# A change to a kernel

A Trainium2 kernel in raw Bass. Each change is traced through the code before it is run; then its result is given, and at the end why.

## The inputs

From the reference program:

~~~python
kernel_name = 'mk_seq_preln_d2_jaxref_r8_1499e8'
~~~

The reference program's inputs, by name, type and shape:

~~~text
L0_attn_hidden_states: float32 [4, 1024, 128]
L0_attn_wq: float32 [128, 128]
L0_attn_bq: float32 [128]
L0_attn_wk: float32 [128, 128]
L0_attn_bk: float32 [128]
L0_attn_wv: float32 [128, 128]
L0_attn_bv: float32 [128]
L0_attn_wo: float32 [128, 128]
L0_attn_bo: float32 [128]
L0_attn_wfq: float32 [128, 128]
L0_attn_bfq: float32 [128]
L0_attn_wfg: float32 [128, 128]
L0_attn_bfg: float32 [128]
L0_attn_up: float32 [16, 1, 8]
L0_attn_uz: float32 [16, 1, 8]
L0_ffn_gate_w: float32 [64, 128]
L0_ffn_gate_b: float32 [64]
L0_ffn_w1: float32 [64, 88, 128]
L0_ffn_w2: float32 [64, 128, 88]
L0_ffn_w3: float32 [64, 88, 128]
L0_ffn_ws1: float32 [176, 128]
L0_ffn_ws2: float32 [128, 176]
L0_ffn_ws3: float32 [176, 128]
L1_attn_ln1_g: float32 [128]
L1_attn_ln1_b: float32 [128]
L1_attn_wq: float32 [128, 128]
L1_attn_wk: float32 [128, 128]
L1_attn_wv: float32 [128, 128]
L1_attn_wo: float32 [128, 128]
L1_attn_bo: float32 [128]
L1_attn_ln2_g: float32 [128]
L1_attn_ln2_b: float32 [128]
L1_attn_w_ff1: float32 [128, 512]
L1_attn_b_ff1: float32 [512]
L1_attn_w_ff2: float32 [512, 128]
L1_attn_b_ff2: float32 [128]
L1_attn_w_d: float32 [128, 128]
L1_attn_b_d: float32 [128]
L1_ffn_router_w: float32 [8, 128]
L1_ffn_gate_w: float32 [8, 128, 256]
L1_ffn_gate_b: float32 [8, 256]
L1_ffn_up_w: float32 [8, 128, 256]
L1_ffn_up_b: float32 [8, 256]
L1_ffn_down_w: float32 [8, 256, 128]
L1_ffn_down_b: float32 [8, 128]
~~~

## The kernel

This version passes the check below. Parts that the changes do not touch are left out, as marked.

~~~python
from contextlib import ExitStack, contextmanager
import concourse.bass as bass
from concourse import mybir
F32 = mybir.dt.float32
F32R = mybir.dt.float32r
BF16 = mybir.dt.bfloat16
I32 = mybir.dt.int32
U32 = mybir.dt.uint32
ALU = mybir.AluOpType
ACT = mybir.ActivationFunctionType
X_AXIS = mybir.AxisListType.X
P = 128
D = 128
B, S = 4, 1024
NT = B * S // P
TB = S // P
# ... lines 17 to 23 left out
LS = 2
# ... lines 25 to 45 left out
def project_batches(nc, t, sem, ps):
    ctx = ExitStack()
    with ctx:
# ... lines 49 to 66 left out
        X, tp, qraw, kraw, vtok, cohi, colo = (t[n] for n in ("X", "tp", "qraw", "kraw", "vtok", "cohi", "colo"))
# ... lines 68 to 82 left out
        def _(sp):
            def rows(b):
                sp.dma_start(X[:, b * TB:(b + 1) * TB, :],
# ... lines 86 to 129 left out
        def _(dve):
            def statistics(b):
                dve.wait_ge(rows_in[b], 16)
                s = Steps(dve, st_own, b * STAT_STEPS, alone=True)
                for i in range(b * TB, (b + 1) * TB):
                    s.done(dve.bn_stats(stats[:, i, :], X[:, i, :]))
# ... lines 136 to 142 left out
            def normalise(b):
# ... lines 144 to 146 left out
                for i in range(TB):
                    n = b * TB + i
                    last = dve.tensor_scalar(xn[:, b % 2, i, :], X[:, n, :], mv[:, n, 0:1], rstd[:, n:n + 1],
# ... lines 150 to 373 left out
    def __init__(self, events, after=None, b=None):
        self.events, self.after = sorted(events, key=lambda x: x[0]), after
# ... lines 376 to 398 left out
def attend(nc, t, sem, ps):
    ctx = ExitStack()
    with ctx:
# ... lines 402 to 428 left out
        def maxima(w, steps):
            lo = HS * (w - 1) - LEAD
            out = []
            for j in range(GH * HT * 2):
                k, r = divmod(j, 4)
                if k in steps:
                    out.append((lo + k + (0.1, 0.2, 0.6, 0.7)[r], "X", w,
# ... lines 436 to 464 left out
        for r in (first_ring, batch0, ring_of(1, False, False)):
            assert all(x[1] == "X" for x in r.events[-Ring.BANKS:])
# ... lines 467 to 523 left out
        def _(e):
            def event(b, ring, n):
# ... lines 526 to 538 left out
                elif kind == "X":
# ... lines 540 to 619 left out
        def _(dve):
# ... lines 621 to 631 left out
            def event(b, ring, n):
# ... lines 633 to 647 left out
                elif kind == "X":
# ... lines 649 to 662 left out
CH = 4
# ... lines 664 to 667 left out
N_TOK = B * S
# ... lines 669 to 707 left out
def project_and_gate(nc, t, sem, ps):
    ctx = ExitStack()
    with ctx:
# ... lines 711 to 727 left out
        X, att, mr, keys = t["X"], t["att"], t["mr"], t["keys"]
# ... lines 729 to 753 left out
        def _(pool):
            pool.wait_ge(loaded, LOADED)
            def bias(c):
                xc = X[:, of_chunk(c), :]
                pool.tensor_tensor(xc, xc, bo[:].unsqueeze(1).broadcast_to([P, CH, D]), ALU.add)\
# ... lines 759 to 905 left out
        def _(dve):
            Steps(dve, own).do(dve.memset(zero[:], 0.0))
            def add_projection(c):
                dve.wait_ge(proj, c + 1)
                dve.wait_ge(biased, c + 1)
                xc = X[:, of_chunk(c), :]
                dve.tensor_tensor(xc, xc, ps[6][:].rearrange("p (k d) -> p k d", k=CH),
                                  ALU.add).then_inc(added, 1)
            def statistics(c):
# ... lines 915 to 917 left out
                for i in tiles:
                    s.done(dve.bn_stats(stats[:, i, :], X[:, i, :]))
# ... lines 920 to 926 left out
            def normalise(c):
# ... lines 928 to 930 left out
                for k in range(CH):
                    i = c * CH + k
                    last = dve.tensor_scalar(xrow[:, c % XR, k, 0:D], X[:, i, :], mr[:, i, 0:1], mr[:, i, 1:2],
# ... lines 934 to 975 left out
            def finish(c):
                dve.wait_ge(down, c + 1)
                xc = X[:, of_chunk(c), :]
                dve.tensor_tensor(xc, xc, ps[6][:].rearrange("p (k d) -> p k d", k=CH),
# ... lines 980 to 1120 left out
def picked_rows(t, sb, sem):
    t["yk"] = [sb(f"yk{i}", [P, CH, K0 * D]) for i in range(EARLY_ROWS)]
    t["yk_in"] = [sem(f"p7_rows_loaded_{i}") for i in range(PICKED)]
def load_picked(sp, t, c):
    y = t["ybuf"].rearrange("(c k p s) d -> c p k (s d)", k=CH, p=P, s=K0)
    sp.dma_start(t["yk"][c % PICKED][:], y[c]).then_inc(t["yk_in"][c % PICKED], 16)
# ... lines 1127 to 1335 left out
def combine_and_attend(nc, t, sem, ps):
    ctx = ExitStack()
    with ctx:
# ... lines 1339 to 1346 left out
        t["yk"] += [sb(f"yk{i}", [P, CH, K0 * D]) for i in range(EARLY_ROWS, YB)]
        yk, ld = t["yk"], t["yk_in"]
# ... lines 1349 to 1362 left out
        X, XO, mr = t["X"], t["XO"], t["mr"]
# ... lines 1364 to 1388 left out
        def _(pool):
            def add_pairs(c):
                pool.wait_ge(ld[c % YB], 16 * (c // YB + 1))
                y = yk[c % YB]
# ... lines 1393 to 1398 left out
            for i in range(NC + 4):
                if there(i - 1):
                    c = i - 1
                    pool.wait_ge(xo_r, (c + 1) * CH)
                    xc = XO[:, tiles(c), :]
                    pool.tensor_tensor(xc, xc, bo[:].unsqueeze(1).broadcast_to([P, CH, D]), ALU.add)\
# ... lines 1405 to 1429 left out
        def _(e):
            e.wait_ge(ld8, LOADED)
            def sum_rows(c):
# ... lines 1433 to 1438 left out
                for s in range(n):
                    last = e.matmul(ps[0][:], t["ident"][:], yk[c % YB][:, :, s * D:(s + 1) * D],
# ... lines 1441 to 1516 left out
        def _(a):
            a.wait_ge(ld8, LOADED)
            def normalise(c, part):
                for k in part:
                    tile = c * CH + k
                    a.activation(XO[:, tile, :], X[:, tile, :], ACT.Identity,
                                 bias=shift[:, tile:tile + 1], scale=rv[:, 0, tile:tile + 1]).then_inc(xo_r, 1)
            def normalise_twice(c):
                a.wait_ge(rst, c + 1)
                for k in range(CH):
                    tile = c * CH + k
                    last = a.activation(h[:, c % 2, k, :], X[:, tile, :], ACT.Identity,
# ... lines 1529 to 1579 left out
        def _(dve):
            dve.wait_ge(ld8, LOADED)
            def add_rows(c):
                dve.wait_ge(summed, c + 1)
                xc = X[:, tiles(c), :]
                dve.tensor_tensor(xc, xc, ps[0][:].rearrange("p (k d) -> p k d", k=CH),
                                  ALU.add).then_inc(xs, 1)
                dve.wait_ge(xs, c + 1)
                for k in range(CH):
                    dve.bn_stats(stats[:, c * CH + k, :], X[:, c * CH + k, :]).then_inc(stat, 1)
# ... lines 1590 to 1634 left out
            def add(b):
                dve.wait_ge(projected, b + 1)
                dve.wait_ge(biased, (b + 1) * CB)
                for c in range(CB):
                    xc = XO[:, b * TB + c * CH:b * TB + (c + 1) * CH, :]
                    dve.tensor_tensor(xc, xc, ps[6 + c][:].rearrange("p (k d) -> p k d", k=CH),
# ... lines 1641 to 1691 left out
def feed_and_experts(nc, t, sem, ps):
    ctx = ExitStack()
    with ctx:
# ... lines 1695 to 1699 left out
        CPS, LIST = NC // LS, N_TOK // LS
# ... lines 1701 to 1704 left out
        rw, before, ones, slot0, tok2, tilenum, fills, biases, ld10 = (t["w10"][n] for n in (
            "rw", "before", "ones", "slot0", "tok2", "tilenum", "fills", "biases", "loaded"))
        LOADED10 = 16 * len(t["w10"]["transfers"])
        w_high, w_low, w_down = (t["w7"][n] for n in ("high", "low", "down"))
        X, XO, mr = t["X"], t["XO"], t["mr"]
# ... lines 1710 to 1726 left out
        whose, base, begin = sb("whose7", [P, TPS]), sb("base7", [P, LS, TPS]), sb("begin7", [P, TPS])
        whose_i, begin_i = sb("whose7i", [P, LS, TPS], I32), sb("begin7i", [P, LS, TPS], I32)
        b_high, b_low = (sb(n, [P, BROW * E1 // P], F32R) for n in ("bias_high", "bias_low"))
        brow = sb("brow", [P, BROW * E1], F32R)
        one2 = sb("one2", [P, P], F32R)
        mx, ex, den, pw = sb("mx7", [P, NT]), sb("ex7", [P, NT, E1]), sb("den7", [P, NT]), sb("pw7", [P, 2, NT])
        xg = sb("xg7", [P, XB, SLOT])
        xh, xl = sb("xh7", [P, 2, P], F32R), sb("xl7", [P, 2, P], F32R)
        sil, hid, hidT = (sb(n, [P, 2, F1]) for n in ("sil7", "hid7", "hidT7"))
        yo, dest = sb("yo7", [P, YB, D]), sb("dest7", [P, 2 * YB], I32)
        nrm, turned, hts, f1, gl, xoturned, xots, d1, xs, stat, own, rst, xb_r = (
            sem("p9_" + n) for n in (
                "normed", "turned", "turned_copied", "ff1_done", "gelu_done", "xo_turned", "xo_copied",
                "product_done", "x_added", "stats", "dve_steps", "rstd_ready", "x_biased"))
        rep_r, cbm, cb_r, begun, w2turned, w2ts, wfdm, wfd_r = (sem("p9_" + n) for n in (
            "bf2_spread", "bias_product", "bias_ready", "begun", "w2_turned", "w2_copied", "w2d_product",
            "w2d_ready"))
        rown, rturned, rts, lgm, ranked, pown, kown = (sem("p10_" + n) for n in (
            "row_normed", "row_turned", "row_copied", "logits", "ranked", "pick_steps", "key_steps"))
        scat = [sem(f"p10_rows_out_{i}") for i in range(RB)]
        counted, town, exd, wown, bsplit, brow_in, one_r = (sem("p10_" + n) for n in (
            "counted", "table_steps", "exp_done", "weight_steps", "bias_split", "bias_rows_in",
            "ones_ready"))
        xld = [sem(f"p11_tile_in_{i}") for i in range(XB)]
        yout = [sem(f"p11_tile_out_{i}") for i in range(YB)]
        xturned, xhs, xls, up, sl, hd, hturned, hTs, dn, yo_r, dest_r = (sem("p11_" + n) for n in (
            "turned", "high", "low", "up_done", "silu_done", "hidden_ready", "hidden_turned", "hidden_copied",
            "down_done", "y_ready", "dest_ready"))
        yld = [sem(f"p12_pairs_in_{i}") for i in range(4)]
        first_r, both_r, st = (sem("p12_" + n) for n in ("first_added", "both_added", "stored"))
        late_r, scaled = sem("p12_late_added"), sem("p12_late_scaled")
        assert LS == 2 and CPS == 4
        late_in = [sem(f"p12_late_pairs_in_{i}") for i in range(4)]
        block = ctx.enter_context(nc.Block())
        PICK_STEPS, KEY_STEPS, TABLE_STEPS, MEAN_STEPS = 4 + 2 * CH, 6 + CH, 14, CH + 1
        pairs = t["ypair"].rearrange("(c k p s) d -> c p k (s d)", k=CH, p=P, s=2)
        out = t["out"].rearrange("b (n k p) d -> (b n) p k d", k=CH, p=P)
        yk = XO[:].rearrange("p (b k) d -> p b (k d)", b=4).rearrange("p b (k d) -> p b k d", k=CH)
        OUT_ROWS = 16 * 2 * CH
        ALL_TILES = LS * TPS
        used = lambda n, of, i: (n - i + of - 1) // of
        row_bank = lambda c: ps[6] if c <= FIRST_LATE else ps[1]
        rank_bank = lambda c: ps[2] if c < FIRST_LATE else ps[1]
        @block.sync
        def _(sp):
            for s in t["spent7"]:
                sp.sem_clear(s)
            sp.wait_ge(bsplit, 2)
            sp.wait_ge(one_r, 4)
            for i, part in enumerate((b_high, b_low)):
                sp.dma_start(f32(brow[i:i + 1, :]).rearrange("a (p n) -> a p n", p=P), f32(part[:]))\
                    .then_inc(brow_in, 16)
            def load_tile(s, j):
                n = s * TPS + j
                at = sp.value_load(begin_i[0:1, s, j:j + 1], min_val=0, max_val=SLOT_ROWS - P)
                if n >= XB:
                    sp.wait_ge(xturned, n - XB + 1)
                    sp.wait_ge(dest_r, n - XB + 1)
                sp.dma_start(xg[:, n % XB, :], t["slots"][bass.ds(at, P), :]).then_inc(xld[n % XB], 16)
            def result_in(c):
                if c % CPS == 0:
                    for i in range(YB):
                        sp.wait_ge(yout[i], 16 * used((c // CPS + 1) * TPS, YB, i))
                if c < CPS:
                    sp.dma_start(yk[:, c % 4, :, :], pairs[c]).then_inc(yld[c % 4], 16)
                else:
                    for p, part_in in ((0, yld[c % 4]), (1, late_in[c % 4])):
                        sp.dma_start(yk[:, c % 4, p * 2:p * 2 + 2, :], pairs[c, :, p * 2:p * 2 + 2, :])\
                            .then_inc(part_in, 16)
            for s in range(LS):
                for i in range(RB):
                    sp.wait_ge(scat[i], OUT_ROWS * ((s + 1) * CPS // RB))
                sp.wait_ge(town, (s + 1) * TABLE_STEPS)
                for j in range(TPS):
                    if s and j >= TPS - 20 and (j - TPS + 20) % 5 == 0:
                        result_in((s - 1) * CPS + (j - TPS + 20) // 5)
                    load_tile(s, j)
            for c in range(CPS):
                sp.wait_ge(both_r, (c + 1) * CH)
                sp.dma_start(out[c], X[:, c * CH:(c + 1) * CH, :]).then_inc(st, 16)
# ... lines 1807 to 1813 stand in the diff
        def _(pool):
            pool.memset(f32(one2[:]), 0.0).then_inc(one_r, 1)
            pool.memset(f32(brow[:]), 0.0).then_inc(one_r, 1)
            pool.memset(total[:], 0.0).then_inc(one_r, 1)
            pool.wait_ge(one_r, 3)
            pool.memset(f32(one2[0:2, :]), 1.0).then_inc(one_r, 1)
            pool.wait_ge(cb_r, 1)
            for c in range(NC):
                cs = slice(c * CH, (c + 1) * CH)
                pool.tensor_tensor(X[:, cs, :], X[:, cs, :], cb[:].unsqueeze(1).broadcast_to([P, CH, D]),
                                   ALU.add).then_inc(xb_r, 1)
            def rstd(c):
                v = mr[:, c * CH:(c + 1) * CH, 1]
                pool.wait_ge(own, (c + 1) * MEAN_STEPS)
                pool.tensor_tensor(v, v, t["neg_half"][:, 0:CH], ALU.pow).then_inc(rst, 1)
            def send(c, k, a):
                if (k, a) == (0, 0):
                    pool.wait_ge(kown, (c + 1) * KEY_STEPS)
                    stand_alone(pool)
                pool.indirect_dma_start(
                    out=t["slots"],
                    out_offset=bass.IndirectOffsetOnAxis(ap=slot[:, c * CH + k, a:a + 1], axis=0),
                    in_=rows[:, c % RB, k, :], in_offset=None).then_inc(scat[c % RB], 16)
            def result_out(n):
                pool.wait_ge(yo_r, n + 1)
                pool.wait_ge(dest_r, n + 1)
                stand_alone(pool)
                pool.indirect_dma_start(
                    out=t["ypair"],
                    out_offset=bass.IndirectOffsetOnAxis(ap=dest[:, n % (2 * YB):n % (2 * YB) + 1], axis=0),
                    in_=yo[:, n % YB, :], in_offset=None, bounds_check=2 * N_TOK - 1,
                    oob_is_err=False).then_inc(yout[n % YB], 16)
            for c in range(NC + 2):
                if 0 <= c - 2 < NC:
                    rstd(c - 2)
                if 0 <= c - 4 < FIRST_LATE:
                    for k in range(CH):
                        for a in range(2):
                            send(c - 4, k, a)
            for n in range(ALL_TILES):
                c, at = FIRST_LATE + n // (2 * CH), n % (2 * CH)
                if c < NC:
                    send(c, at // 2, at % 2)
                result_out(n)
            for i in range(YB):
                pool.wait_ge(yout[i], 16 * used(ALL_TILES, YB, i))
        @block.tensor
        def _(e):
            e.wait_ge(ld, LOADED)
            def turn(c):
                e.wait_ge(nrm, c + 1)
                if c:
                    e.wait_ge(hts, c)
                for k in range(CH):
                    last = e.transpose(ps[0][:, k * P:(k + 1) * P], h[:, c % 2, k, :], t["ident"][:])
                last.then_inc(turned, 1)
            def turn_sources(c):
                if c >= 4:
                    e.wait_ge(rts, c - 3)
                if c:
                    e.wait_ge(xots, c)
                for k in range(CH):
                    last = e.transpose(ps[6][:, k * P:(k + 1) * P], XO[:, c * CH + k, :], t["ident"][:])
                last.then_inc(xoturned, 1)
            def hidden(c):
                e.wait_ge(hts, c + 1)
                for n in range(NF):
                    if c:
                        e.wait_ge(gl, (c - 1) * NF + n + 1)
                    if n == 0 and c >= 4:
                        e.wait_ge(pown, (c - 4) * PICK_STEPS + 1)
                    if n == 1 and c >= 5:
                        e.wait_ge(kown, (c - 5) * KEY_STEPS + 1)
                    e.matmul(ps[1 + n][:], wf1[:, n * P:(n + 1) * P], hT[:, c % 2, :], start=True,
                             stop=True).then_inc(f1, 1)
            def turn_rows(c):
                e.wait_ge(rown, c + 1)
                if c <= FIRST_LATE:
                    e.wait_ge(xots, min(c + 4, NC))
                elif c == FIRST_LATE + 1:
# ... lines 1894 to 1913 left out
            def ranks(c, at):
# ... lines 1915 to 1927 left out
                e.matmul(r.rearrange("p (k e) -> p k e", e=E1), ones[:],
                         total[:, c // CPS:c // CPS + 1, :].broadcast_to([P, CH, E1]), start=False, stop=True)\
# ... lines 1930 to 1954 left out
            def count_tokens(l, at):
                e.wait_ge(kown, ((l + 1) * CPS - 1) * KEY_STEPS + 2)
# ... lines 1957 to 2037 left out
                    if n + 1 < ALL_TILES:
                        expert_of(n + 1)
                if 0 <= n - 1 < ALL_TILES:
                    turn_hidden(n - 1)
                if 0 <= n - 2 < ALL_TILES:
                    down(n - 2)
                if n + 2 < ALL_TILES:
                    turn_tile(n + 2)
                if n == 0:
                    ranks(5, NC)
                elif n == 1:
                    turn_rows(6)
                elif n == 2:
                    logits(6, NC)
                elif n == 3:
                    turn_rows(7)
                elif n == 4:
                    ranks(6, NC)
                elif n == 5:
                    logits(7, NC)
                elif n == 7:
                    ranks(7, NC)
                elif n == 9:
                    count_tokens(1, ps[1])
        @block.scalar
        def _(a):
            a.wait_ge(ld, LOADED)
            def turned_rows(c):
                a.wait_ge(turned, c + 1)
                if c >= 2:
                    a.wait_ge(f1, (c - 1) * NF)
                a.activation(hT[:, c % 2, :], ps[0][:], ACT.Identity, bias=lncol[:, 1:2],
                             scale=lncol[:, 0:1]).then_inc(hts, 1)
            def turned_sources(c):
                a.wait_ge(xoturned, c + 1)
                if c >= 2:
                    a.wait_ge(d1, c - 1)
                a.activation(xoT[:, c % 2, :], ps[6][:], ACT.Copy).then_inc(xots, 1)
            def hidden(c):
                if c >= 2:
                    a.wait_ge(d1, c - 1)
                for n in range(NF):
                    a.wait_ge(f1, c * NF + n + 1)
                    a.activation(f[:, c % 2, n, :], ps[1 + n][:], ACT.Gelu_apprx_tanh,
                                 bias=bf1[:, n:n + 1]).then_inc(gl, 1)
            def router_rows(c):
                a.wait_ge(rturned, c + 1)
                if c:
                    a.wait_ge(lgm, c)
                a.activation(xfT[:], row_bank(c)[:], ACT.Copy).then_inc(rts, 1)
            turned_rows(0)
            turned_sources(0)
            a.wait_ge(w2turned, 1)
            a.activation(wf2T[:], ps[5][:], ACT.Copy).then_inc(w2ts, 1)
            for c in range(NC + 1):
                if 0 <= c - 3 < NC:
                    router_rows(c - 3)
                if c < NC:
                    hidden(c)
                if c == 0:
                    a.wait_ge(wfdm, 1)
                    a.activation(wfd[:], ps[5][:], ACT.Copy).then_inc(wfd_r, 1)
                if c + 1 < NC:
                    turned_rows(c + 1)
                    turned_sources(c + 1)
            def high(n):
                a.wait_ge(xturned, n + 1)
                if n >= 2:
                    a.wait_ge(up, n - 1)
                a.activation(xh[:, n % 2, :], ps[0][:, 0:P], ACT.Copy, bias=1.0).then_inc(xhs, 1)
            def silu(n):
                a.wait_ge(up, n + 1)
                if n >= 2:
                    a.wait_ge(hd, n - 1)
                a.activation(sil[:, n % 2, :], ps[2 + n % 2][:, 0:F1], ACT.Silu).then_inc(sl, 1)
            def hidden_rows(n):
                a.wait_ge(hturned, n + 1)
                if n >= 2:
                    a.wait_ge(dn, n - 1)
                a.activation(hidT[:, n % 2, :], ps[4 + n % 2][:, 0:F1], ACT.Copy).then_inc(hTs, 1)
# ... lines 2118 to 2124 stand in the diff
                    last = a.activation(y, y, ACT.Copy, scale=pw[:, 1, c * CH + k:c * CH + k + 1])
                last.then_inc(scaled, 1)
            for n in range(2):
                high(n)
            for n in range(ALL_TILES + 1):
                if n < ALL_TILES:
                    silu(n)
                if n:
                    hidden_rows(n - 1)
                if n + 2 < ALL_TILES:
                    high(n + 2)
                if n == 1:
                    router_rows(6)
                elif n == 3:
                    router_rows(7)
                elif n == 14:
                    a.wait_ge(wown, 2)
                    a.activation(ex[:], ex[:], ACT.Exp).then_inc(exd, 1)
            for c in range(CPS, NC):
                scale_second(c)
        @block.vector
        def _(dve):
            dve.wait_ge(ld, LOADED)
            dve.tensor_copy(bf2rep[:], bf2[:].broadcast_to([P, P])).then_inc(rep_r, 1)
            def normalise(c):
                if c >= 2:
                    dve.wait_ge(turned, c - 1)
                for k in range(CH):
                    tile = c * CH + k
                    last = dve.tensor_scalar(h[:, c % 2, k, :], XO[:, tile, :], mr[:, tile, 0:1],
                                             mr[:, tile, 1:2], ALU.subtract, ALU.mult)
                last.then_inc(nrm, 1)
            def add_product(c):
                dve.wait_ge(d1, c + 1)
                dve.wait_ge(xb_r, c + 1)
                xc = X[:, c * CH:(c + 1) * CH, :]
                dve.tensor_tensor(xc, xc, ps[5 + 2 * (c % 2)][:].rearrange("p (k d) -> p k d", k=CH),
                                  ALU.add).then_inc(xs, 1)
                dve.wait_ge(xs, c + 1)
                for k in range(CH):
                    dve.bn_stats(stats[:, c * CH + k, :], X[:, c * CH + k, :]).then_inc(stat, 1)
                dve.wait_ge(stat, (c + 1) * CH)
                cs = slice(c * CH, (c + 1) * CH)
                s = Steps(dve, own, c * MEAN_STEPS, alone=True)
                for k in range(CH):
                    s.done(dve.bn_aggr(mr[:, c * CH + k, :], stats[:, c * CH + k, :]))
                s.settle()
                s.done(dve.tensor_scalar(mr[:, cs, 1], mr[:, cs, 1], EPS, None, ALU.add))
                assert s.n == MEAN_STEPS
            def normalise_rows(c):
                dve.wait_ge(rst, c + 1)
                if c >= RB:
                    dve.wait_ge(scat[c % RB], OUT_ROWS * (c // RB))
                for k in range(CH):
                    tile = c * CH + k
                    last = dve.tensor_scalar(rows[:, c % RB, k, 0:D], X[:, tile, :], mr[:, tile, 0:1],
                                             mr[:, tile, 1:2], ALU.subtract, ALU.mult)
                last.then_inc(rown, 1)
            def pick(c):
                s = Steps(dve, pown, c * PICK_STEPS, alone=True)
                cs = slice(c * CH, (c + 1) * CH)
                dve.wait_ge(lgm, c + 1)
                s.do(dve.tensor_copy(lg[:, cs, :], ps[1][:, 0:CH * E1].rearrange("p (k e) -> p k e", e=E1)))
                for k in range(CH):
                    s.done(dve.max(best[:, k, :], lg[:, c * CH + k, :]))
                s.settle()
                s.do(dve.memset(best[:, :, 2:8], 3.0e38))
                for k in range(CH):
                    s.done(dve.match_replace(left[:, k, :], best[:, k, :], lg[:, c * CH + k, :], -3.0e38))
                s.settle()
                s.do(dve.tensor_tensor(mask[:, cs, :], left[:], lg[:, cs, :], ALU.not_equal))
                if c:
                    dve.wait_ge(kown, (c - 1) * KEY_STEPS + 2)
                s.done(dve.reduce_sum(inchunk[:], mask[:, cs, :].rearrange("p k e -> p e k"), X_AXIS))
                assert s.n == PICK_STEPS, s.n
            def places(c):
                s = Steps(dve, kown, c * KEY_STEPS, alone=True)
                cs, l = slice(c * CH, (c + 1) * CH), c // CPS
                dve.wait_ge(ranked, c + 1)
                s.done(dve.tensor_tensor(key[:, cs, :], rank_bank(c)[:, 0:CH * E1].rearrange("p (k e) -> p k e", e=E1),
# ... lines 2205 to 2228 left out
                s = Steps(dve, town, l * TABLE_STEPS)
                dve.wait_ge(counted, l + 1)
                M = NT // LS
                s.do(dve.tensor_copy(count[:], at[:, 0:E1]))
                s.do(dve.tensor_tensor(above[:], count[:].unsqueeze(2).broadcast_to([P, E1, M]),
                                       fills[:, 0:M].unsqueeze(1).broadcast_to([P, E1, M]), ALU.is_gt))
                s.do(dve.reduce_sum(tiles[:], above[:], X_AXIS))
                s.do(dve.tensor_tensor_scan(upto[:], tiles[:], nil[:], 0.0, ALU.add, ALU.add))
                s.done(dve.tensor_tensor(past[:], tilenum[:].unsqueeze(2).broadcast_to([P, TPS, E1]),
                                         per_expert(upto[:]), ALU.is_ge))
                s.do(dve.tensor_scalar(tiles[:], tiles[:], -float(P), float(LIST), ALU.mult, ALU.add))
                s.do(dve.reduce_sum(whose[:], past[:], X_AXIS))
                s.do(dve.tensor_tensor(past[:], past[:], per_expert(tiles[:]), ALU.mult))
                s.done(dve.reduce_sum(begin[:], past[:], X_AXIS))
                s.do(dve.tensor_scalar(base[:, l, :], whose[:], float(LIST), None, ALU.mult))
                s.done(dve.scalar_tensor_tensor(out=begin[:], in0=tilenum[:], scalar=float(P), in1=begin[:],
                                                op0=ALU.mult, op1=ALU.add))
                s.do(dve.tensor_scalar(whose[:], whose[:], float(E1 - 1), None, ALU.min))
                s.done(dve.tensor_scalar(begin_i[:, l, :], begin[:], float(l * SET_ROWS), None, ALU.add))
                s.do(dve.tensor_copy(whose_i[:, l, :], whose[:]))
                assert s.n == TABLE_STEPS, s.n
            def over(ap):
                return ap.unsqueeze(2).broadcast_to([P, NT, E1])
            def exponents():
                s = Steps(dve, wown)
                s.do(dve.reduce_max(mx[:], lg[:], X_AXIS))
                s.done(dve.tensor_tensor(ex[:], lg[:], over(mx[:]), ALU.subtract))
            def shares():
                s = Steps(dve, wown, 2)
                dve.wait_ge(exd, 1)
                s.do(dve.reduce_sum(den[:], ex[:], X_AXIS))
                s.do(dve.reciprocal(den[:], den[:]))
                s.do(dve.tensor_tensor(ex[:], ex[:], over(den[:]), ALU.mult))
                s.done(dve.tensor_tensor(ex[:], ex[:], mask[:], ALU.mult))
            def shares_of_two():
                s = Steps(dve, wown, 6)
                s.settle()
                s.do(dve.reduce_sum(den[:], ex[:], X_AXIS))
                s.do(dve.tensor_scalar(den[:], den[:], 1e-9, None, ALU.add))
                s.do(dve.reciprocal(den[:], den[:]))
                s.done(dve.tensor_tensor(ex[:], ex[:], over(den[:]), ALU.mult))
            def share(a):
                s = Steps(dve, wown, 10 + 3 * a)
                s.settle()
                s.do(dve.tensor_tensor(lg[:], key[:], over(place[:, :, 1 - a]), ALU.is_equal))
                s.do(dve.tensor_tensor(lg[:], lg[:], ex[:], ALU.mult))
                s.done(dve.reduce_sum(pw[:, a, :], lg[:], X_AXIS))
            def low(n):
                dve.wait_ge(xhs, n + 1)
                if n >= 2:
                    dve.wait_ge(up, n - 1)
                dve.scalar_tensor_tensor(out=xl[:, n % 2, :], in0=ps[0][:, 0:P], scalar=1.0, in1=f32(xh[:, n % 2, :]),
                                         op0=ALU.add, op1=ALU.subtract).then_inc(xls, 1)
                dve.wait_ge(xld[n % XB], 16 * (n // XB + 1))
                d, (l, j) = n % (2 * YB), divmod(n, TPS)
                dve.scalar_tensor_tensor(out=dest[:, d:d + 1], in0=xg[:, n % XB, D:D + 1],
                                         scalar=base[:, l, j:j + 1], in1=xg[:, n % XB, D + 1:D + 2],
                                         op0=ALU.is_le, op1=ALU.add).then_inc(dest_r, 1)
            def hidden(n):
                dve.wait_ge(sl, n + 1)
                if n >= 2:
                    dve.wait_ge(hturned, n - 1)
                dve.tensor_tensor(hid[:, n % 2, :], sil[:, n % 2, :], ps[2 + n % 2][:, F1:2 * F1], ALU.mult)\
                    .then_inc(hd, 1)
            def result(n):
                dve.wait_ge(dn, n + 1)
                if n >= YB:
                    dve.wait_ge(yout[n % YB], 16 * (n // YB))
                dve.tensor_copy(yo[:, n % YB, :], ps[6 + n % 2][:, 0:D]).then_inc(yo_r, 1)
            def add_pair(c, a, done):
                dve.wait_ge(wown, 16)
                dve.wait_ge(yld[c % 4], 16 * (c // 4 + 1))
                for k in range(CH):
                    tile = c * CH + k
                    if a:
                        dve.wait_ge(first_r, tile + 1)
                    if c >= CPS and k == CH // 2:
                        dve.wait_ge(late_in[c % 4], 16)
                    dve.scalar_tensor_tensor(out=X[:, tile, :], in0=yk[:, c % 4, k, a * D:(a + 1) * D],
                                             scalar=pw[:, a, tile:tile + 1], in1=X[:, tile, :],
# ... lines 2309 to 2318 stand in the diff
                if 0 <= c - 2 < NC:
                    add_product(c - 2)
                if c + 1 < NC:
                    normalise(c + 1)
                if c == 0:
                    split_biases()
                if 0 <= c - 4 < NC:
                    places(c - 4)
                if 0 <= c - 3 < NC:
                    pick(c - 3)
                if 0 <= c - 2 < NC:
                    normalise_rows(c - 2)
            add_product(NC - 1)
            for n in range(2):
                low(n)
            for n in range(ALL_TILES + 2):
                if n < ALL_TILES:
                    hidden(n)
                if 0 <= n - 2:
                    result(n - 2)
                if n + 2 < ALL_TILES:
                    low(n + 2)
                if n == 0:
                    places(5)
                    normalise_rows(7)
                elif n == 2:
                    pick(6)
                elif n == 4:
                    places(6)
                elif n == 5:
                    pick(7)
                elif n == 7:
                    places(7)
                elif n == 9:
                    table(1, ps[1])
                elif n == 13:
                    exponents()
                elif n == 16:
                    shares()
                elif n == 18:
                    shares_of_two()
                elif n in (20, 22):
                    share((n - 20) // 2)
                at = n - ALL_TILES + 4 * CPS
                if 0 <= at < 4 * CPS and at % 2 == 0:
                    if at % 4 == 0:
                        add_pair(at // 4, 0, first_r)
                    else:
                        add_pair(at // 4, 1, both_r)
            for c in range(CPS, NC):
                add_late(c)
def network(nc, t):
    with ExitStack() as ctx:
        def sb(name, shape, dt=F32, c=ctx):
            return c.enter_context(nc.sbuf_tensor(name, shape, dt))
        def sem(name):
            return ctx.enter_context(nc.semaphore(name))
        @contextmanager
        def passing():
            with ExitStack() as c:
                made = []
                def new(name):
                    made.append(c.enter_context(nc.semaphore(name)))
                    return made[-1]
                yield new, made
        psum = ctx.enter_context(nc.psum_tensor("psum", [P, 4096], F32))
        ps = [psum[:, i * 512:(i + 1) * 512] for i in range(8)]
        t["tp"] = t["bank01"] = psum[:, 0:1024]
        t["bank67"] = psum[:, 3072:4096]
        t["bank23"], t["bank45"] = psum[:, 1024:2048], psum[:, 2048:3072]
        t["scores"] = psum[:, 0:2048].rearrange("p (a b c) -> p a b c", a=2, b=2)
        ident = sb("ident", [P, P])
        t["X"] = sb("X", [P, NT, D])
        t["mv"], t["mr"] = sb("mv_all", [P, 2, NT]), sb("mean_rstd", [P, NT, 2])
        t["neg_half"] = sb("neg_half", [P, NT])
        t["stat_sem"], t["keys_in"] = sem("p3_stats"), sem("p4_keys_in")
        t["ident_dram"], t["ident_sb"] = t["ident"], ident
        t["ident"] = ident
        t["w4"] = gate_weights(t, sb, sem)
        t["keys"] = sb("keys", [P, HALF_GROUPS])
# ... lines 2399 to 2497 left out
~~~

## The check

Each version is built for the chip and then run in the instruction-level simulator with its race detector on. The run must end, and the outputs must be finite and agree with the reference within bounds. A version can fail by a data race, a semaphore race, a deadlock, NaN or inf, wrong values, a read of memory that it has not written, or a refusal by the build. The simulator fills memory that was never written with NaN and refuses most reads of bytes that still belong to an earlier tile.

## Change 1, to the kernel above

~~~diff
--- before.py
+++ after.py
@@ -1807,7 +1807,7 @@
             for c in range(CPS, NC):
                 result_in(c)
             for c in range(CPS, NC):
-                sp.wait_ge(late_r, c - CPS + 1)
+                sp.wait_ge(late_r, 2 * (c - CPS + 1))
                 sp.dma_start(out[c], X[:, c * CH:(c + 1) * CH, :]).then_inc(st, 16)
             sp.wait_ge(st, 16 * NC)
         @block.gpsimd
@@ -2118,7 +2118,7 @@
             def scale_second(c):
                 a.wait_ge(wown, 16)
                 a.wait_ge(yld[c % 4], 16 * (c // 4 + 1))
-                for k in range(CH):
+                for k in range(1, CH):
                     if k == CH // 2:
                         a.wait_ge(late_in[c % 4], 16)
                     y = yk[:, c % 4, k, D:2 * D]
@@ -2309,10 +2309,14 @@
                                              op0=ALU.mult, op1=ALU.add).then_inc(done, 1)
             def add_late(c):
                 add_pair(c, 0, first_r)
+                tile = c * CH
+                dve.scalar_tensor_tensor(out=X[:, tile, :], in0=yk[:, c % 4, 0, D:2 * D],
+                                         scalar=pw[:, 1, tile:tile + 1], in1=X[:, tile, :],
+                                         op0=ALU.mult, op1=ALU.add).then_inc(late_r, 1)
                 dve.wait_ge(first_r, (c + 1) * CH)
                 dve.wait_ge(scaled, c - CPS + 1)
-                xc = X[:, c * CH:(c + 1) * CH, :]
-                dve.tensor_tensor(xc, xc, yk[:, c % 4, :, D:2 * D], ALU.add).then_inc(late_r, 1)
+                xc = X[:, tile + 1:tile + CH, :]
+                dve.tensor_tensor(xc, xc, yk[:, c % 4, 1:CH, D:2 * D], ALU.add).then_inc(late_r, 1)
             for c in range(NC + 1):
                 if c == NC:
                     table(0, ps[0])
~~~

### Trace

1. The diff, hunk by hunk.
   - Sync queue: the wait before the late `out[c]` store goes from `late_r >= c - CPS + 1` to `late_r >= 2 * (c - CPS + 1)`.
   - Scalar queue: `scale_second` loops `k` over 1..3 instead of 0..3, so `yk[:, c % 4, 0, D:2D]` stays unscaled.
   - Vector queue: `add_late` gains a `scalar_tensor_tensor` on `X[:, tile, :]` with `tile = c*CH`, reading `yk[:, c%4, 0, D:2D]` and `pw[:, 1, tile]` and incrementing `late_r`. The final `tensor_tensor` shrinks to tiles `tile+1..tile+3` and also increments `late_r`.

2. Arithmetic. Before: X += yk_first * pw0, Scalar scales all four second halves by pw1, then Vector adds. After: k = 0 gets `yk * pw[:,1,tile] + X` directly, and k = 1..3 get the scaled halves. `yk[:, c % 4, 1:CH, D:2*D]` and `X[:, tile+1:tile+CH, :]` are both [P, 3, 128]. `add_pair` with a = 1 uses the same form, `op0=mult, op1=add`. The values agree if the ordering holds.

3. Counts on `late_r`. c = 4: increments 1 and 2, sync waits 2. c = 5: waits 4. c = 7: waits 8, total 8. Both increments come from Vector, a strict FIFO. Could the wait for 2 be met by other increments? Those of c = 5 come later, and c = 4's own two make exactly 2. Each wait needs every increment issued so far for its chunk, so no mix of increments meets it early. The name `late_r` has no other printed user.

4. Who orders the new instruction after `add_pair(c, 0, first_r)`? That call issues, for c = 4, tile = 16:
   `dve.scalar_tensor_tensor(out=X[:, tile, :], ... in1=X[:, tile, :], ...).then_inc(done, 1)`
   for k = 0, 1, 2, 3, incrementing `first_r` to 17..20. Inside it, `if a: dve.wait_ge(first_r, tile + 1)` is skipped because a = 0. The new instruction then reads and writes X[:, 16, :], which k = 0 wrote, and the `dve.wait_ge(first_r, (c + 1) * CH)` stands after it, not before.

5. Is some other wait sufficient? Between the k = 0 write of X[:,16,:] and the new read stand the instructions k = 1, 2, 3 and the wait `late_in[0] >= 16` at k = 2. That wait concerns a DMA semaphore and says nothing of the completion of that k = 0 write. No wait on `first_r` with value at least 17 stands between them. The second pass in `add_pair` takes exactly this wait, `first_r >= tile + 1`, before reading the tile of its first pass, although there too three instructions lie between for the same k. The Trainium skill (VectorE, on DRAIN) says that a same-engine read after write is not made safe by the drain and wants a semaphore; it also says one intervening Vector instruction removes the stale read on silicon.

6. So does distance close it? The check uses a race detector over orderings. The code's own habits bear on how it treats the engine: `dve.wait_ge(xs, c + 1)` between `tensor_tensor` and `bn_stats`, and `Steps` with `settle` before dependent steps. In `add_product`, `dve.wait_ge(stat, (c + 1) * CH)` waits for all four `bn_stats` before the first `bn_aggr`, where tile 0's statistics are already three instructions back. That is consistent with a detector that credits semaphores, not distance. How `Steps` is defined is in left-out lines, so its `alone=True` cannot be judged.

7. Other accesses of the new instruction. `yk[:, c%4, 0, D:2D]` comes by the DMA on `yld[c % 4]` for p = 0 (k = 0, 1). `add_pair` waited `yld >= 32` for c = 4, so the data has landed. Scalar no longer writes k = 0, so nothing races there. `pw[:, 1, ...]` is covered by `wown >= 16`: the last share raises it to 10 + 3 + 3 = 16. Operands are SBUF fp32 with a [P, 1] scalar, a form already used in `add_pair`. These close.

8. The final `tensor_tensor` touches tiles 17..19, after `first_r >= 20` and `scaled >= 1`. It is disjoint from the new write on tile 16, so no conflict. Scalar's `last.then_inc(scaled, 1)` stays on k = 3; its loop is non-empty and in FIFO order. The k = 2 test `k == CH // 2` is still met, so the `late_in` wait remains. The store waits for both `late_r` increments, which cover all four tiles. No cycle appears, since Vector's new instruction waits on nothing.

9. Weighing. Everything closes except step 4: a Vector read and rewrite of X[:, c*CH, :] with no semaphore wait on the Vector write three instructions earlier. It holds on every schedule from c = 4. The forecast is that the race detector reports the pair on X, the remaining doubt being whether it credits intervening instructions.

Verdict before the run: it fails with a data race (chance of passing: 12 in 100).

### Result

The version failed with a data race.

~~~text
RaceCondition: Single-core race (core 0)
READ(X) without proper synchronization with prior op WRITE(X) which is DVE instruction #2731, but this READ is only synchronized with DVE instructions through #2730.
Prior Instruction I-23892 : DVE TensorScalarPtr wait:S[p12_pairs_in_0]>=32 out=[dt.float32@X_set+2048:[[4096, 128], [1, 128]]] in=[dt.float32@XO_set:[[4096, 128], [1, 128]], dt.float32@pw7_set+16:[[64, 128], [1, 1]], dt.float32@X_set+2048:[[4096, 128], [1, 128]]] op0=AluOpType.mult reverse0=False op1=AluOpType.add reverse1=False apply_transpose=False is_tensor_scalar_addr=False is_scalar_tensor_tensor=True is_tensor_tensor_scan=False negate_second_output=False  update:S[p12_first_added]++1
Current Instruction I-23897 : DVE TensorScalarPtr out=[dt.float32@X_set+2048:[[4096, 128], [1, 128]]] in=[dt.float32@XO_set+128:[[4096, 128], [1, 128]], dt.float32@pw7_set+48:[[64, 128], [1, 1]], dt.float32@X_set+2048:[[4096, 128], [1, 128]]] op0=AluOpType.mult reverse0=False op1=AluOpType.add reverse1=False apply_transpose=False is_tensor_scalar_addr=False is_scalar_tensor_tensor=True is_tensor_tensor_scan=False negate_second_output=False  update:S[p12_late_added]++1
~~~

## Trying a fix

Step 4 found it: prior I-23892 is `add_pair(4, 0, first_r)` at k = 0, writing `X_set+2048` (tile 16) as DVE #2731; I-23897 reads it while synchronized only through #2730. A wait for `first_r` at `tile + 1`, 17 here, before the new instruction supplies the missing order.

~~~diff
--- before.py
+++ after.py
@@ -2311,4 +2311,5 @@
                 add_pair(c, 0, first_r)
                 tile = c * CH
+                dve.wait_ge(first_r, tile + 1)
                 dve.scalar_tensor_tensor(out=X[:, tile, :], in0=yk[:, c % 4, 0, D:2 * D],
                                          scalar=pw[:, 1, tile:tile + 1], in1=X[:, tile, :],
~~~

For c = 4 to 7 the wait asks for `first_r` at 17, 21, 25 and 29, which the k = 0 instruction of the same chunk reaches, so it orders both the read and the rewrite of that tile. Those increments are issued earlier on the same queue, so no deadlock arises. The wider wait still guards the other three tiles, and two `late_r` increments per chunk match the store's waits. The small doubt is a second fault hidden behind the first. Chance of passing: 95 in 100.

The patched version passed the check.

The run confirms the cause and the patch; the patched version was not run on a chip. The added `dve.wait_ge(first_r, tile + 1)` cures the fault with a real completion order, and asks for the k = 0 update alone rather than all four. It keeps all of the change. In exchange, the new instruction may no longer start before that update completes. No other printed place needs mending.

## Why change 1 failed

The check does not count issue order on the Vector queue as completion: the message credits that queue only up to the instruction before the writer. Before the change, `dve.wait_ge(first_r, (c + 1) * CH)` stood between the first-half updates and the final `tensor_tensor`, and the new instruction was placed above it.

Likely only the checker objects, and the chip would give right values (not run). The Trainium skill's Vector page reports stale reads, measured on a [P, 1] scalar operand and on the tail of a tile, between consecutive Vector instructions, and one intervening Vector instruction removed them; here k = 1, 2, 3 intervene. That is a measurement, not a guarantee.

The trace in hindsight. The forecast was right, and step 4 decided it. Step 5 is false in "there too three instructions lie between": between the two `add_pair` passes of a chunk, `hidden`, `result` and mostly `low` are issued as well, so at least nine intervene. Step 9 is false in "the Vector write three instructions earlier": k = 1, 2, 3 lie between, so the write is the fourth Vector compute instruction back. Step 6 miscounts in the same way in "tile 0's statistics are already three instructions back": three `bn_stats` lie between, so they are four back. Step 6 inferred the detector's rule from the code's habits and left `Steps` open; the result settles that distance earns no credit here, without showing how `Steps` is defined.

To carry over. When an instruction is inserted ahead of an existing completion wait, check whether it reads what an earlier instruction on the same Vector queue wrote; for this check, intervening instructions do not replace a wait that establishes the writer's completion.
